# A change to a kernel

A Trainium2 kernel in raw Bass. Each change is traced through the code before it is run; then its result is given, and at the end why.

## The inputs

From the reference program:

~~~python
kernel_name = 'mk_seq_postln_d1_jaxref_r4_8a79c0'
~~~

The reference program's inputs, by name, type and shape:

~~~text
L0_attn_hidden_states: float32 [8, 1024, 256]
L0_attn_w_in: float32 [1024, 256]
L0_attn_w_conv: float32 [512, 1, 4]
L0_attn_w_xproj: float32 [96, 512]
L0_attn_w_dt: float32 [512, 64]
L0_attn_b_dt: float32 [512]
L0_attn_A_log: float32 [512, 16]
L0_attn_D: float32 [512]
L0_attn_w_out: float32 [256, 512]
L0_ffn_W_qkv: float32 [256, 768]
L0_ffn_b_qkv: float32 [768]
L0_ffn_W_gate: float32 [256, 8]
L0_ffn_b_gate: float32 [8]
L0_ffn_W_experts: float32 [8, 256, 256]
L0_ffn_b_experts: float32 [8, 256]
~~~

## The kernel

This version passes the check below. Parts that the changes do not touch are left out, as marked.

~~~python
from contextlib import ExitStack
import concourse.bass as bass
from concourse import mybir
F32 = mybir.dt.float32
BF16 = mybir.dt.bfloat16
F32R = mybir.dt.float32r
ALU = mybir.AluOpType
ACT = mybir.ActivationFunctionType
AX = mybir.AxisListType
P = 128
NB = 8
T = 1024
TT = T // P
H = 256
KH = H // P
DIN = 512
M = DIN // P
NS = 16
R = 64
KC = 4
PAD = KC - 1
HALF = 512
HEADS = 16
HD = H // HEADS
E = 8
QR = 6 * HD
# ... lines 27 to 29 left out
VC = 32
# ... lines 31 to 33 left out
def layer_norm_stats(dve, stats, ln, chain, value):
    mean_e, mean_o, dev_e, dev_o = (stats[:, :, i] for i in (1, 4, 2, 5))
    dve.tensor_tensor(ln[:, 0, :], mean_e, mean_o, ALU.add).then_inc(chain, 1)
    dve.tensor_tensor(ln[:, 2, :], mean_e, mean_o, ALU.subtract).then_inc(chain, 1)
    dve.tensor_tensor(ln[:, 1, :], dev_e, dev_o, ALU.add).then_inc(chain, 1)
    dve.wait_ge(chain, value(3))
    dve.scalar_tensor_tensor(out=ln[:, 2, :], in0=ln[:, 2, :], scalar=0.25, in1=ln[:, 2, :],
                             op0=ALU.mult, op1=ALU.mult).then_inc(chain, 1)
    dve.tensor_scalar(ln[:, 0, :], ln[:, 0, :], 0.5, None, ALU.mult).then_inc(chain, 1)
    dve.wait_ge(chain, value(4))
    return dve.scalar_tensor_tensor(out=ln[:, 1, :], in0=ln[:, 1, :], scalar=1.0 / H, in1=ln[:, 2, :],
                                    op0=ALU.mult, op1=ALU.add)
def mamba_phase(nc, d):
    with ExitStack() as ctx:
        def sb(name, shape, dt=F32):
            return ctx.enter_context(nc.sbuf_tensor(name, shape, dt))
        def sem(name):
            return ctx.enter_context(nc.semaphore(name))
        ps = ctx.enter_context(nc.psum_tensor("ps1", [P, 8, HALF], F32))
        def pair(i):
            return ps[:, 2 * i:2 * i + 2, :].rearrange("p a b -> p (a b)")
# ... lines 55 to 57 left out
        w_out = sb("w_out", [P, M, H])
# ... lines 59 to 67 left out
        x_nat = sb("x_nat", [P, TT, H])
# ... lines 69 to 131 left out
        s_ve = sem("mean_var_done")
# ... lines 133 to 170 left out
        def _(pool):
            pool.sem_inc(s_zc, 4)
# ... lines 173 to 176 left out
            for m in range(M):
                pool.tensor_scalar(d_diag[:, m, :], ident[:, :], d_col[:, m:m + 1], None, ALU.mult).then_inc(s_const, 1)
            pool.wait_ge(s_a, 1)
            pool.tensor_scalar(a_col[:, :, :], a_col[:, :, :], -1.0, None, ALU.mult).then_inc(s_const, 1)
            pool.wait_ge(s_const, CONSTS)
            def conv_pool(b):
# ... lines 183 to 185 left out
                for j in range(KC):
                    tap = sp_x[:, j % 2, :] if j else conv[m]
                    weight = w_conv[:, m, j:j + 1].broadcast_to([P, T])
                    mult = pool.tensor_tensor(tap, h_raw[:, m, j:j + T], weight, ALU.mult)
                    if j:
                        mult.then_inc(s_cvp, 1)
                        pool.wait_ge(s_cvp, at + (2 * j - 1))
                        pool.tensor_tensor(conv[m], conv[m], tap, ALU.add).then_inc(s_cvp if j < KC - 1 else s_cvpd, 1)
                        if j < KC - 1:
                            pool.wait_ge(s_cvp, at + 2 * j)
            def softplus_pool(b):
# ... lines 197 to 199 left out
                pool.tensor_tensor(sp_d[m], sp_e[m], ones, ALU.add).then_inc(s_spp, 1)
# ... lines 201 to 206 left out
                pool.tensor_tensor(sp_d[m], sp_l[m], sp_d[m], ALU.add).then_inc(s_spp, 1)
                pool.wait_ge(s_spp, b * 4 + 4)
                pool.wait_ge(s_relu, b * M + (m + 1))
                pool.tensor_tensor(delta[:, m, :], delta[:, m, :], sp_d[m], ALU.add).then_inc(s_dlp, 1)
            with pool.Fori(0, NB) as b:
                conv_pool(b)
                softplus_pool(b)
                for m in range(M):
# ... lines 215 to 218 left out
                    pool.tensor_tensor(u[:, m, :], delta[:, m, :], hs[:, m, :], ALU.mult).then_inc(s_u, 1)
                for mp in range(M // 2):
                    with pool.Fori(0, NS // 2) as n2:
                        for k in range(2):
                            i = b * UNITS + n2 * 2 + (mp * NS + k)
                            for mi in range(2):
# ... lines 225 to 227 left out
                                pool.tensor_tensor(zC[:, mi, :], z[:, mi, :], c_rows[:, k, :], ALU.mult).then_inc(s_zc, 1)
        @block.tensor
        def _(pe):
            pe.sem_inc(s_y, 2)
# ... lines 232 to 234 left out
            def rows(i, n):
                pe.wait_ge(s_dbx, i * 2 + 2)
                for half in range(2):
                    mm = pe.matmul(ps[:, 4 + half, :], sel_of(n), bc_parts[:, half * HALF:(half + 1) * HALF],
                                   start=True, stop=True)
                mm.then_inc(s_b, 1)
                pe.wait_ge(s_cs, i + 1)
                for half in range(2):
                    mm = pe.matmul(ps[:, 6 + half, :], sel_of(n + NS), bc_parts[:, half * HALF:(half + 1) * HALF],
                                   start=True, stop=True)
                mm.then_inc(s_c, 1)
            def add(i, mi, last=False):
                pe.wait_ge(s_zc, i * 2 + (mi + 5))
                for half in range(2):
                    mm = pe.matmul(ps[:, 2 * mi + half, :], ident[:, :], zC[:, mi, half * HALF:(half + 1) * HALF],
                                   start=False, stop=last, skip_group_check=True)
                mm.then_inc(s_y, 1)
            def in_proj(m, to):
                for half in range(2):
                    for k in range(KH):
                        mm = pe.matmul(ps[:, 2 * to + half, :], w_in[:, k, m * P:(m + 1) * P],
                                       xT[:, k, half * HALF:(half + 1) * HALF], start=(k == 0), stop=(k == KH - 1))
                mm.then_inc(s_in, 1)
            def out_proj(b):
                for t in range(TT):
                    for m in range(M):
                        mm = pe.matmul(ps[:, (6 if t < 4 else 4) + t % 4 // 2, (t % 2) * H:(t % 2 + 1) * H],
                                       yg[:, m, t * P:(t + 1) * P], w_out[:, m, :], start=(m == 0), stop=(m == M - 1))
                    if t % 4 == 3:
                        mm.then_inc(s_o, 1)
            def batch(b, first):
# ... lines 266 to 279 left out
                for j, m in enumerate(CONV_END):
                    pe.wait_ge(s_hs, b * M + (j + 1))
                    for half in range(2):
                        mm = pe.matmul(ps[0:R + 2 * NS, 4 + half, :], w_xp[:, m, :], hs[:, m, half * HALF:(half + 1) * HALF],
                                       start=(j == 0), stop=(j == M - 1))
                mm.then_inc(s_xp, 1)
                pe.wait_ge(s_dt, b + 1)
                for m in range(M):
# ... lines 288 to 291 left out
                    for half in range(2):
                        mm = pe.matmul(ps[:, 2 * ((m + 3) % M) + half, :], w_dt[:, m * P:(m + 1) * P],
                                       dt[:, half * HALF:(half + 1) * HALF], start=True, stop=True)
                    mm.then_inc(s_dtp, 1)
# ... lines 296 to 305 left out
                for mp in range(M // 2):
# ... lines 307 to 311 left out
                    for mi in range(2):
                        for half in range(2):
                            pe.matmul(ps[:, 2 * mi + half, :], d_diag[:, 2 * mp + mi, :],
# ... lines 315 to 321 left out
                    with pe.Fori(0, NS // 2 - 1) as n2:
                        for k in range(2):
                            n = n2 * 2 + k
                            add(i0 + n, 0)
                            rows(i0 + n + 2, n + 2)
                            add(i0 + n, 1)
                    for n in (NS - 2, NS - 1):
                        add(i0 + n, 0, n == NS - 1)
                        if not mp:
                            rows(i0 + n + 2, n + 2 - NS)
                        add(i0 + n, 1, n == NS - 1)
# ... lines 333 to 340 left out
        def _(act):
            act.sem_inc(s_cs, 1)
# ... lines 343 to 345 left out
            def gate_silu(b, m):
                act.wait_ge(s_in, b * (2 * M) + (M + m + 1))
                act.activation(s_res[:, m, :], pair(m % 2), ACT.Silu).then_inc(s_ev, 1)
# ... lines 349 to 351 left out
            def inv_std(b):
                act.wait_ge(s_ve, b + 1)
                act.activation(rstd[:, :], ln[:, 1, :], ACT.Ln, bias=eps_col[:, :]).then_inc(s_lv, 1)
                act.wait_ge(s_lv, b + 1)
                act.activation(rstd[:, :], rstd[:, :], ACT.Exp, scale=-0.5).then_inc(s_rs, 1)
            def batch(b, first):
                for j, m in enumerate(ORDER):
                    act.wait_ge(s_in, b * (2 * M) + (j + 1))
                    act.activation(h_raw[:, m, PAD:PAD + T], pair(m), ACT.Copy).then_inc(s_ev, 1)
# ... lines 361 to 367 left out
                act.activation(dt[:, :], pair(2)[0:R, :], ACT.Copy).then_inc(s_dt, 1)
                for m in range(M):
                    act.wait_ge(s_dtp, b * M + (m + 1))
                    pr = pair((m + 3) % M)
                    act.activation(sp_e[m], pr, ACT.Abs, bias=b_dt[:, m:m + 1]).then_inc(s_abs, 1)
                for m in (M - 1, 0, 1, 2):
                    act.wait_ge(s_abs, b * M + (m + 1))
                    act.activation(sp_e[m], sp_e[m], ACT.Exp, scale=-1.0).then_inc(s_exp, 1)
# ... lines 376 to 380 left out
                for mp in range(M // 2):
# ... lines 382 to 384 left out
                    with act.Fori(0, NS // 2) as n2:
                        for k in range(2):
                            i = b * UNITS + n2 * 2 + (mp * NS + k)
                            for mi in range(2):
                                m = 2 * mp + mi
                                act.wait_ge(s_z, i * 2 + (mi + 1))
                                act.activation(dA[:, mi, :], delta[:, m, :], ACT.Exp,
                                               scale=a_col[:, m, ds(n2 * 2 + k, 1)]).then_inc(s_da, 1)
                                if mi == 0:
                                    act.wait_ge(s_c, i + 1)
                                    act.wait_ge(s_zc, i * 2 + 2)
                                    act.activation(c_rows[:, k, :], pair(3), ACT.Copy).then_inc(s_cs, 1)
                    if mp == 0 and not first:
                        inv_std(b - 1)
# ... lines 399 to 401 left out
            inv_std(NB - 1)
        @block.vector
        def _(dve):
            dve.sem_inc(s_z, 2)
            dve.sem_inc(s_dbx, 2)
            dve.wait_ge(s_w, WEIGHTS)
            dve.wait_ge(s_const, CONSTS)
            def conv_dve(b):
                for j, m in enumerate(ORDER[1:]):
                    dve.wait_ge(s_ev, b * (2 * M) + (j + 2))
                    dve.tensor_scalar(conv[m], h_raw[:, m, 0:T], w_conv[:, m, 0:1], None, ALU.mult).then_inc(s_cv, 1)
                    for tap in range(1, KC):
                        dve.wait_ge(s_cv, b * ((M - 1) * (KC - 1)) + (j * (KC - 1) + tap))
                        dve.scalar_tensor_tensor(out=conv[m], in0=h_raw[:, m, tap:tap + T], scalar=w_conv[:, m, tap:tap + 1],
                                                 in1=conv[m], op0=ALU.mult, op1=ALU.add)\
                           .then_inc(s_cv if tap < KC - 1 else s_cvd, 1)
            def split_bc(b):
                dve.wait_ge(s_xp, b + 1)
                bc = pair(2)[R:R + 2 * NS, :]
# ... lines 421 to 429 left out
            def softplus_end(b):
                for m in range(M):
                    dve.wait_ge(s_abs, b * M + (m + 1))
                    dve.tensor_scalar(delta[:, m, :], pair((m + 3) % M), b_dt[:, m:m + 1], 0.0, ALU.add, ALU.max).then_inc(s_relu, 1)
                tiles = M - 1
                st = b * (3 * tiles)
                for m in range(tiles):
                    dve.wait_ge(s_exp, b * M + (m + 2))
                    dve.tensor_scalar(sp_d[m], sp_e[m], 1.0, -1.0, ALU.add, ALU.add).then_inc(s_spc, 1)
# ... lines 439 to 441 left out
                for m in range(tiles):
                    dve.wait_ge(s_spc, st + (tiles + m + 1))
                    dve.wait_ge(s_ln, b * M + (m + 2))
                    dve.tensor_tensor(sp_d[m], sp_l[m], sp_d[m], ALU.add).then_inc(s_spc, 1)
                    dve.wait_ge(s_spc, st + (2 * tiles + m + 1))
                    dve.wait_ge(s_relu, b * M + (m + 1))
                    dve.tensor_tensor(delta[:, m, :], delta[:, m, :], sp_d[m], ALU.add).then_inc(s_dl, 1)
            def residual(b):
                dve.wait_ge(s_xn, (b + 1) * 16)
                for i in range(2):
                    dve.wait_ge(s_o, b * 2 + (i + 1))
                    to = x_nat[:, 4 * i:4 * i + 4, :].rearrange("p t h -> p (t h)")
                    dve.tensor_tensor(to, to, pair(3 - i), ALU.add).then_inc(s_r, 1)
# ... lines 455 to 458 left out
                layer_norm_stats(dve, stats, ln, s_lns, lambda k: b * (TT + 5) + (TT + k)).then_inc(s_ve, 1)
            def ln_out(b):
                dve.wait_ge(s_rs, b + 1)
                for t in range(TT):
                    dve.tensor_scalar(x_nat[:, t, :], x_nat[:, t, :], ln[:, 0, t:t + 1], rstd[:, t:t + 1],
                                      ALU.subtract, ALU.mult).then_inc(s_x1, 1)
            def scan(b, mp, n):
# ... lines 466 to 468 left out
                for mi in range(2):
                    dve.wait_ge(s_z, i * 2 + (mi + 1))
                    dve.tensor_tensor(dBx[:, mi, :], u[:, 2 * mp + mi, :], pair(2), ALU.mult).then_inc(s_dbx, 1)
                for mi in range(2):
# ... lines 473 to 475 left out
                    dve.tensor_tensor_scan(z[:, mi, :], dA[:, mi, :], dBx[:, mi, :], 0.0,
                                           ALU.mult, ALU.add).then_inc(s_z, 1)
            def gate(b, mp):
                dve.wait_ge(s_y, b * (M * NS) + ((mp + 1) * 2 * NS + 2))
                for mi in range(2):
                    dve.tensor_tensor(yg[:, 2 * mp + mi, :], s_res[:, 2 * mp + mi, :], pair(mi), ALU.mult).then_inc(s_yg, 1)
# ... lines 482 to 504 left out
def attention_phase(nc, d):
    with ExitStack() as ctx:
        def sb(name, shape, dt=F32):
            return ctx.enter_context(nc.sbuf_tensor(name, shape, dt))
        def sem(name):
            return ctx.enter_context(nc.semaphore(name))
        ps = ctx.enter_context(nc.psum_tensor("ps2", [P, 8, HALF], F32))
        def pair(i):
            return ps[:, 2 * i:2 * i + 2, :].rearrange("p a b -> p (a b)")
        GV = H + E
        QUARTERS = P // VC
        w_qk = sb("w_qk", [P, 2, KH, 2 * H], F32R)
        w_vg = sb("w_vg", [P, 2, KH, GV], F32R)
        w_e = sb("w_e", [P, 2, KH, E * H], F32R)
        b_e = sb("b_e", [E, H])
# ... lines 520 to 522 left out
        low = sb("low", [P, E, E])
        eps_col = sb("eps_col2", [P, 1])
        x_in = sb("x_in", [P, TT, H])
        acc = sb("acc", [P, TT, H])
        x1T = sb("x1T", [P, 2, KH, T], F32R)
        qk_parts = sb("qk_parts", [P, 3, 2, T], BF16)
        q_st = sb("q_st", [QM, HEADS, T], BF16)
        k_st = sb("k_st", [QM, HEADS, T], BF16)
        v_all = sb("v_all", [P, TT, H])
        v_h = sb("v_h", [P, TT, VC])
        gate = sb("gate", [P, TT, E])
        g_one = sb("g_one", [P, 3, TT])
        comb = sb("comb", [P, TT, E])
        neg_max = sb("neg_max", [P, TT])
        m_rest = sb("m_rest", [P, 2, TT])
        m_bf = sb("m_bf", [P, 2, TT], BF16)
        m_parts = sb("m_parts", [P, 3, TT])
        m_rows = sb("m_rows", [3 * TT, P], BF16)
# ... lines 541 to 546 stand in the diff
        o_sb = sb("o_sb", [P, T // QUARTERS])
        r_sum = sb("r_sum", [P, 2, QUARTERS, 1])
        att = sb("att", [P, TT, H])
        stats = sb("stats2", [P, TT, 6])
        ln = sb("ln2", [P, 3, TT])
        rstd = sb("rstd2", [P, TT])
        s_wq = sem("qk_weights_loaded")
        s_w = sem("weights_loaded2")
        s_const = sem("constants_ready2")
        s_wh = sem("weights_high_part")
        s_ws = sem("weights_split")
        s_x = sem("x1_loaded")
        s_xh = sem("x1T_high_part")
        s_xt = sem("x1_transposed")
        s_xte = sem("x1T_ready")
        s_qk = sem("qk_proj_done")
        s_sp = sem("qk_split_step")
        s_parts = sem("qk_parts_done")
        s_qst = (sem("qk_parts_stored_even"), sem("qk_parts_stored_odd"))
        s_stk = sem("stacks_loaded")
        s_v = sem("v_gate_proj_done")
        s_ve = sem("v_gate_taken")
        s_g = sem("gate_step")
        s_gl = sem("gate_logits_shifted")
        s_ge = sem("gate_exp_done")
        s_rk = sem("gate_ranked")
        s_cb = sem("combine_done")
# ... lines 574 to 581 stand in the diff
        s_mx = sem("max_done")
        s_ms = sem("max_split_step")
        s_mp = sem("max_parts_done")
        s_mt = sem("max_transposed")
        s_mr = sem("max_rows_ready")
        s_md = sem("max_rows_stacked")
        s_st = sem("scoresT_ready")
        s_p = sem("probs_ready")
        s_vh = sem("v_head_ready")
        s_pv = sem("pv_tile_done")
        s_o = sem("o_taken")
        s_ot = sem("o_transposed")
        s_rc = sem("row_sum_inverted")
        s_nm = sem("head_normalised")
        s_at = sem("attention_added")
        s_lns = sem("ln2_step")
        s_mv = sem("mean_var_done2")
        s_lv = sem("log_var_done2")
        s_rs = sem("rstd_done2")
        s_y = sem("out_tile_done")
        s_done = sem("out_stored")
# ... lines 603 to 611 stand in the diff
        def _(sp):
            def load_x(b):
                sp.dma_start(x_in[:, :, :], d["x1"][ds(b, 1)].rearrange("o (t p) h -> p (o t) h", p=P)).then_inc(s_x, 16)
            load_x(0)
            sp.dma_start(ident[:, :], d["ident"]).then_inc(s_wq, 16)
            sp.dma_start(raw_qk, d["w_qk"].rearrange("(k p) n -> p k n", p=P)).then_inc(s_wq, 16)
            sp.dma_start(b_qk[:, :], d["b_qk"]).then_inc(s_wq, 16)
            for dst, src in ((raw_vg, d["w_vg"]), (raw_e, d["w_e"])):
                sp.dma_start(dst, src.rearrange("(k p) n -> p k n", p=P)).then_inc(s_w, 16)
            for dst, src in ((b_e, d["b_e"]), (b_vg, d["b_vg"].broadcast_to([P, GV]))):
                sp.dma_start(dst[:, :], src).then_inc(s_w, 16)
            sp.dma_start(low[:, :, :], d["low"]).then_inc(s_w, 16)
            sp.sem_inc(s_done, 16)
            sp.sem_inc(s_md, 16)
            sp.sem_inc(s_qst[0], 16)
            sp.sem_inc(s_qst[1], 16)
# ... lines 628 to 632 left out
            def load_stacks(b):
                sp.wait_ge(s_qst[0], (b + 1) * (16 * KH) + 16)
                sp.wait_ge(s_qst[1], (b + 1) * (16 * KH) + 16)
                for j in range(6):
                    for stack, part, first in ((q_st, QPART[j], 0), (k_st, KPART[j], H)):
                        sp.dma_start(stack[j * HD:(j + 1) * HD, :, :],
                                     d["qk"][part, first:first + H, :].rearrange("(h r) t -> r h t", r=HD)).then_inc(s_stk, 16)
            def max_rows(b, h):
                sp.wait_ge(s_mr, b * HEADS + h + 2)
                for part in range(3):
                    sp.dma_start(q_st[QR + part:QR + part + 1, ds(h, 1), :].rearrange("p o (c q) -> p (o c) q", q=P),
                                 m_rows[part * TT:(part + 1) * TT, :]).then_inc(s_md, 16)
            def store_out(b):
                sp.wait_ge(s_y, (b + 1) * TT)
                sp.dma_start(d["out"][ds(b, 1)].rearrange("o (t p) h -> p (o t) h", p=P), att[:, :, :]).then_inc(s_done, 16)
            store_parts(0)
# ... lines 649 to 655 stand in the diff
                store_parts(b + 1)
                sp.wait_ge(s_p, (b + 1) * (HEADS * 2 * TT) + 2)
                load_stacks(b + 1)
                store_out(b)
            with sp.Fori(0, HEADS) as h:
                max_rows(NB - 1, h)
            store_out(NB - 1)
            sp.wait_ge(s_done, (NB + 1) * 16)
# ... lines 664 to 669 stand in the diff
            pool.wait_ge(s_const, 2)
            pool.memset(v_h[:, :, HD:HD + 1], 1.0).then_inc(s_const, 1)
# ... lines 672 to 677 stand in the diff
                        pool.wait_ge(s_pv, (b * HEADS + h) * TT + last)
                        pool.tensor_copy(v_h[:, first:last, 0:HD], v_all[:, first:last, ds(h * HD, HD)]).then_inc(s_vh, 1)
        @block.tensor
        def _(pe):
            pe.wait_ge(s_wq, 16 * 3)
            def head(stack, rows, h, first, n):
                return stack[0:rows, ds(h, 1), first:first + n].rearrange("p o c -> p (o c)")
            def scores(b, h, qt, half):
                g = b * HEADS + h
                if half == 0:
                    pe.wait_ge(s_mx, g * TT + (qt + 1))
                mm = pe.matmul(ps[:, 2 * (qt % 2) + half, :], head(q_st, QR, h, qt * P, P),
                               head(k_st, QR, h, half * HALF, HALF), start=True, stop=True)
                if half == 1:
                    mm.then_inc(s_sc, 1)
            def turn_max(b, h, normalised):
                pe.wait_ge(s_nm, normalised + 1)
                pe.wait_ge(s_mp, b * HEADS + h + 1)
                pe.transpose(ps[0:3 * TT, 7, 0:P], m_parts[:, :, :].rearrange("p c t -> p (c t)"), ident[:, :]).then_inc(s_mt, 1)
            def scores_t(b, h, kt, half):
                g = b * HEADS + h
# ... lines 699 to 701 left out
                pe.matmul(ps[:, 4 + half, :], head(k_st, QM, h, kt * P, P),
                          head(q_st, QM, h, half * HALF, HALF), start=True, stop=True).then_inc(s_st, 1)
            def weigh_v(b, h, kt):
                g = b * HEADS + h
# ... lines 706 to 711 left out
                for j in range(QUARTERS):
                    mm = pe.matmul(ps[VC * j:VC * (j + 1), 6, 0:n], v_h[:, kt, :], probs[:, kt, j * n:(j + 1) * n],
                                   start=(kt == 0), stop=(kt == TT - 1), skip_group_check=True)
                mm.then_inc(s_pv, 1)
            def turn_o(b, h, turned=False):
                g = b * HEADS + h
# ... lines 718 to 720 left out
                pe.wait_ge(s_nm, g + 1)
                for i in range(2):
                    mm = pe.transpose(ps[:, 7, i * P:(i + 1) * P], o_sb[:, i * P:(i + 1) * P], ident[:, :])
                mm.then_inc(s_ot, 1)
            def turn_x(b, k):
                pe.wait_ge(s_x, (b + 1) * 16)
                pe.wait_ge(s_mx, b * (HEADS * TT) + 2)
                for t in range(TT):
                    mm = pe.transpose(ps[:, 2 * k + t // 4, (t % 4) * P:(t % 4 + 1) * P],
                                      x_in[:, t, k * P:(k + 1) * P], ident[:, :])
                mm.then_inc(s_xt, 1)
            def qk_proj(b, mt, half):
# ... lines 733 to 736 left out
                for i, (k, w, x) in enumerate(TERMS):
                    mm = pe.matmul(ps[:, 2 * (mt % 2) + half, :], w_qk[:, w, k, mt * P:(mt + 1) * P],
                                   x1T[:, x, k, half * HALF:(half + 1) * HALF], start=(i == 0), stop=(i == len(TERMS) - 1))
                if half == 1:
                    mm.then_inc(s_qk, 1)
            def v_proj(b, t):
                if t < 4:
                    pe.wait_ge(s_parts, b * (2 * KH) + (3 + t // 2))
                else:
                    pe.wait_ge(s_ve, b * TT + (t - 3))
                for i, (k, w, x) in enumerate(TERMS):
                    mm = pe.matmul(ps[:, t % 4, 0:GV], x1T[:, x, k, t * P:(t + 1) * P], w_vg[:, w, k, :],
                                   start=(i == 0), stop=(i == len(TERMS) - 1))
                mm.then_inc(s_v, 1)
            def step(b, h, before, ahead, front):
                turned = ahead or h == HEADS - PRE
                for kt in range(TT):
                    for half in range(2):
                        scores_t(b, h, kt, half)
                        if ahead:
                            scores(b, h + PRE, kt, half)
                    if before and kt < 2:
                        weigh_v(b, h - 1, 5 + kt)
                    if before and kt == 1:
                        weigh_v(b, h - 1, TT - 1)
                    if kt >= 3:
                        weigh_v(b, h, kt - 3)
                    if turned and kt == 3:
                        turn_max(b, h + 1, b * HEADS + h - 1 if before else b * HEADS)
                    if before and kt == 6:
                        turn_o(b, h - 1, turned)
# ... lines 768 to 774 stand in the diff
                step(b, HEADS - 2, True, False, {} if not more else
                     {0: [(turn_x, (0,))], 1: [(turn_x, (1,))], 3: [(qk_proj, (0, 0))], 4: [(qk_proj, (0, 1))],
                      5: [(qk_proj, (1, 0))], 6: [(qk_proj, (1, 1))]})
                step(b, HEADS - 1, True, False, {} if not more else
                     {0: [(qk_proj, (2, 0))], 1: [(qk_proj, (2, 1))], 2: [(qk_proj, (3, 0))], 3: [(qk_proj, (3, 1))]})
                for kt in range(5, TT):
                    weigh_v(b, HEADS - 1, kt)
                if more:
# ... lines 783 to 801 stand in the diff
                            for half in range(2):
# ... lines 803 to 816 stand in the diff
                        mm.then_inc(s_eb, 1)
            for k in range(KH):
                turn_x(0, k)
            pe.wait_ge(s_ws, 1)
            for mt in range(2 * KH):
                for half in range(2):
                    qk_proj(0, mt, half)
            pe.wait_ge(s_ws, 3)
            pe.wait_ge(s_w, WEIGHTS)
            for t in range(4):
                v_proj(0, t)
            pe.wait_ge(s_const, CONSTS)
            experts(0)
            with pe.Fori(0, NB - 1) as b:
                heads(b, True)
                experts(b + 1)
            heads(NB - 1, False)
        @block.scalar
        def _(act):
            act.sem_inc(s_p, 2)
            act.sem_inc(s_mr, 1)
            act.sem_inc(s_o, 1)
            act.wait_ge(s_w, WEIGHTS)
            act.wait_ge(s_const, CONSTS)
            def exp_unit(b, h, kt, half):
                g = b * HEADS + h
                act.wait_ge(s_st, g * (2 * TT) + (2 * kt + half + 1))
                act.wait_ge(s_pv, g * TT + (kt + 1))
                act.activation(probs[:, kt, half * HALF:(half + 1) * HALF], ps[:, 4 + half, :], ACT.Exp,
                               scale=HD ** -0.5).then_inc(s_p, 1)
            def take_o(b, h):
                g = b * HEADS + h
                act.wait_ge(s_pv, g * TT + 2 * TT)
                act.wait_ge(s_ot, g + 1)
                act.activation(o_sb[:, :], ps[:, 6, 0:T // QUARTERS], ACT.Copy).then_inc(s_o, 1)
            def take_max(b, h):
                g = b * HEADS + h
                act.wait_ge(s_mt, g + 1)
                act.wait_ge(s_md, g * 48 + 16)
                act.activation(m_rows[:, :], ps[0:3 * TT, 7, 0:P], ACT.Copy).then_inc(s_mr, 1)
            def step(b, h, before, turned):
                for kt in range(TT):
                    for half in range(2):
                        exp_unit(b, h, kt, half)
                        if before and kt == 2 and half == 0:
                            take_o(b, h - 1)
                        if turned and kt == 4 and half == 0:
                            take_max(b, h + 1)
            def heads(b):
                step(b, 0, False, True)
                with act.Fori(1, HEADS - 1) as h:
                    step(b, h, True, True)
                step(b, HEADS - 1, True, False)
                take_o(b, HEADS - 1)
            def inv_std(b):
                act.wait_ge(s_mv, b + 1)
# ... lines 873 to 895 stand in the diff
            dve.wait_ge(s_wq, 16 * 3)
            def split_weights(i, parts, raw):
                dve.tensor_copy(parts[:, 0, :, :], raw).then_inc(s_wh, 1)
                dve.wait_ge(s_wh, i + 1)
                dve.tensor_tensor(parts[:, 1, :, :], raw, parts[:, 0, :, :], ALU.subtract).then_inc(s_ws, 1)
            def take_x(b, k):
                dve.wait_ge(s_xt, b * KH + (k + 1))
                dve.tensor_copy(x1T[:, 0, k, :], pair(k)).then_inc(s_xh, 1)
                dve.wait_ge(s_xh, b * KH + (k + 1))
                dve.tensor_tensor(x1T[:, 1, k, :], pair(k), x1T[:, 0, k, :], ALU.subtract).then_inc(s_xte, 1)
            def split_qk(b, mt):
                at = b * (2 * KH * 3) + mt * 3
                bias = b_qk[:, mt:mt + 1]
                part = [qk_parts[:, i, mt % 2, :] for i in range(3)]
                dve.wait_ge(s_qk, b * (2 * KH) + (mt + 1))
                dve.wait_ge(s_qst[mt % 2], b * (16 * KH) + (16 * (mt // 2) + 16))
                dve.tensor_scalar(part[0], pair(mt % 2), bias, None, ALU.add).then_inc(s_sp, 1)
                dve.wait_ge(s_sp, at + 1)
                dve.scalar_tensor_tensor(out=pair(mt % 2), in0=pair(mt % 2), scalar=bias, in1=part[0],
                                         op0=ALU.add, op1=ALU.subtract).then_inc(s_sp, 1)
                dve.wait_ge(s_sp, at + 2)
                dve.tensor_copy(part[1], pair(mt % 2)).then_inc(s_sp, 1)
                dve.wait_ge(s_sp, at + 3)
                dve.tensor_tensor(part[2], pair(mt % 2), part[1], ALU.subtract).then_inc(s_parts, 1)
            def split_max(b, h, stage):
                g = b * HEADS + h
# ... lines 922 to 938 left out
            def take_max(b, h, qt, before):
                if before and qt < 4:
                    split_max(b, h - 1, qt)
                    if qt == 0:
                        dve.wait_ge(s_ms, (b * HEADS + h - 1) * 4 + 2)
                dve.wait_ge(s_sc, (b * HEADS + h) * TT + (qt + 1))
                dve.tensor_reduce(neg_max[:, qt:qt + 1], pair(qt % 2), AX.X, ALU.max, negate=True).then_inc(s_mx, 1)
            def normalise(b, h):
                g = b * HEADS + h
                o = ps[:, 7, 0:2 * P].rearrange("p (i j c) -> p i j c", i=2, c=VC)
                to = att[:, :, ds(h * HD, HD)].rearrange("p (j i) c -> p i j c", i=2)
# ... lines 950 to 952 left out
                dve.tensor_tensor(to, o[:, :, :, 0:HD], r_sum[:, :, :, :].broadcast_to([P, 2, QUARTERS, HD]),
                                  ALU.mult).then_inc(s_nm, 1)
            def step(b, h, before):
                for qt in range(TT):
                    take_max(b, h + PRE, qt, True)
                    if qt == TT - 1 and before:
                        normalise(b, h - 1)
            def heads(b, more):
                dve.wait_ge(s_done, (b + 1) * 16)
                step(b, 0, False)
                with dve.Fori(1, HEADS - PRE) as h:
                    step(b, h, True)
                for stage in range(4):
                    split_max(b, HEADS - 1, stage)
                if more:
                    take_x(b + 1, 0)
                    take_x(b + 1, 1)
                    split_qk(b + 1, 0)
                normalise(b, HEADS - 3)
                if more:
                    for mt in (1, 2, 3):
                        split_qk(b + 1, mt)
                normalise(b, HEADS - 2)
                if more:
                    for t in range(4):
                        take_v(b + 1, t)
# ... lines 979 to 985 stand in the diff
                    dve.wait_ge(s_at, b * 4 + (t // 2 + 1))
                    dve.bn_stats(stats[:, t, :], att[:, t, :]).then_inc(s_lns, 1)
            def ln_stats(b):
                dve.wait_ge(s_lns, b * (TT + 5) + TT)
                layer_norm_stats(dve, stats, ln, s_lns, lambda k: b * (TT + 5) + (TT + k)).then_inc(s_mv, 1)
            def ln_out(b):
                dve.wait_ge(s_rs, b + 1)
                for t in range(TT):
                    dve.tensor_scalar(att[:, t, :], att[:, t, :], ln[:, 0, t:t + 1], rstd[:, t:t + 1],
                                      ALU.subtract, ALU.mult).then_inc(s_y, 1)
            def take_v(b, t):
                dve.wait_ge(s_v, b * TT + (t + 1))
                v = ps[:, t % 4, :]
                dve.tensor_tensor(v_all[:, t, :], v[:, 0:H], b_vg[:, 0:H], ALU.add)
                dve.tensor_tensor(gate[:, t, :], v[:, H:GV], b_vg[:, H:GV], ALU.add).then_inc(s_ve, 1)
            def experts(b, late):
# ... lines 1002 to 1004 left out
                dve.wait_ge(s_ve, (b + 1) * TT)
                dve.tensor_reduce(g_one[:, 0, :], gate[:, :, :], AX.X, ALU.max).then_inc(s_g, 1)
                dve.wait_ge(s_g, at + 1)
                dve.tensor_tensor(gate[:, :, :], gate[:, :, :], g_one[:, 0, :].unsqueeze(2).broadcast_to([P, TT, E]),
                                  ALU.subtract).then_inc(s_gl, 1)
                dve.wait_ge(s_ge, b + 1)
                dve.tensor_reduce(g_one[:, 1, :], gate[:, :, :], AX.X, ALU.add).then_inc(s_g, 1)
                dve.wait_ge(s_g, at + 2)
                dve.reciprocal(g_one[:, 2, :], g_one[:, 1, :]).then_inc(s_g, 1)
                dve.wait_ge(s_g, at + 3)
                dve.tensor_tensor(gate[:, :, :], gate[:, :, :], g_one[:, 2, :].unsqueeze(2).broadcast_to([P, TT, E]),
                                  ALU.mult).then_inc(s_g, 1)
                dve.wait_ge(s_g, at + 4)
                other = gate[:, :, :].unsqueeze(2).broadcast_to([P, TT, E, E])
                own = gate[:, :, :].unsqueeze(3).broadcast_to([P, TT, E, E])
                dve.tensor_tensor(g_cmp[:, 0, :, :, :], other, own, ALU.is_equal).then_inc(s_g, 1)
                dve.tensor_tensor(g_cmp[:, 1, :, :, :], other, own, ALU.is_gt)
                dve.wait_ge(s_g, at + 5)
                dve.tensor_tensor(g_cmp[:, 0, :, :, :], g_cmp[:, 0, :, :, :],
                                  low[:, :, :].unsqueeze(1).broadcast_to([P, TT, E, E]), ALU.mult).then_inc(s_g, 1)
                dve.wait_ge(s_g, at + 6)
                dve.tensor_tensor(g_cmp[:, 0, :, :, :], g_cmp[:, 0, :, :, :], g_cmp[:, 1, :, :, :], ALU.add).then_inc(s_g, 1)
                dve.wait_ge(s_g, at + 7)
                dve.tensor_reduce(g_cmp[:, 1, :, :, 0], g_cmp[:, 0, :, :, :], AX.X, ALU.add).then_inc(s_rk, 1)
# ... lines 1029 to 1070 stand in the diff
            for mt in range(2 * KH):
                split_qk(0, mt)
            dve.wait_ge(s_w, WEIGHTS)
            split_weights(1, w_vg, raw_vg)
            split_weights(2, w_e, raw_e)
            dve.wait_ge(s_const, CONSTS)
            for t in range(4):
                take_v(0, t)
            experts(0, None)
            with dve.Fori(0, NB - 1) as b:
                heads(b, True)
                experts(b + 1, b)
            heads(NB - 1, False)
            for i in range(4):
                add_experts(NB - 1, 2 * i, 2 * i + 2)
                ln_sums(NB - 1, 2 * i, 2 * i + 2)
            ln_stats(NB - 1)
# ... lines 1088 to 1091 left out
def kernel(**inputs):
# ... lines 1093 to 1105 left out
    low = np.broadcast_to(np.tril(np.ones((E, E), np.float32), -1), (P, E, E))
    arrays = {
# ... lines 1108 to 1113 left out
        "w_qk": qkv[:, 0:2 * H], "w_vg": np.concatenate([qkv[:, 2 * H:], a["L0_ffn_W_gate"]], axis=1),
        "b_qk": bq[0:2 * H].reshape(2 * KH, P).T, "b_vg": np.concatenate([bq[2 * H:], a["L0_ffn_b_gate"]])[None, :],
        "w_e": a["L0_ffn_W_experts"].transpose(1, 0, 2).reshape(H, E * H), "b_e": a["L0_ffn_b_experts"],
# ... lines 1117 to 1124 left out
    d["out"] = nc.dram_tensor("out", (NB, T, H), F32, kind="ExternalOutput").ap()
    d["x1"] = nc.dram_tensor("x1_scratch", (NB, T, H), F32, kind="Internal").ap()
# ... lines 1127 to 1130 left out
~~~

## The check

Each version is built for the chip and then run in the instruction-level simulator with its race detector on. The run must end, and the outputs must be finite and agree with the reference within bounds. A version can fail by a data race, a semaphore race, a deadlock, NaN or inf, wrong values, a read of memory that it has not written, or a refusal by the build. The simulator fills memory that was never written with NaN and refuses most reads of bytes that still belong to an earlier tile. The race detector takes semaphore waits and drains, with what follows from them, as order. Queue order serves between TensorE's matmuls and transposes, except in the row-tile case below; on another engine it does not order a compute instruction's write after an earlier compute instruction's read, whatever the distance. It also counts as data races, when nothing orders them, two engines on one PSUM bank and 32-partition quadrant, reads included; two matmuls from different row tiles of one tiling mode into one bank and quadrant; and two Pool instructions in which different Q7 cores both read or both write the same 16 partitions, the cores being counted from each operand's start partition. A wait on an engine's compute instruction covers its earlier compute instructions. Most reads of SBUF or PSUM bytes last written under another tensor's name are refused, padding included.

## Change 1, to the kernel above

~~~diff
--- before.py
+++ after.py
@@ -541,6 +541,7 @@
         probs = sb("probs", [P, TT, T])
         g_cmp = probs[:, 0, :].rearrange("p (s t e f) -> p s t e f", s=2, t=TT, e=E)
         combT = probs[0:E, 1, :]
+        scaled = probs[:, 2, :].rearrange("p (s e n) -> p s e n", s=2, e=2)
         raw_e = probs[:, 0:4, :].rearrange("p t n -> p (t n)").rearrange("p (k n) -> p k n", k=KH)
         raw_qk = probs[:, 4, :].rearrange("p (k n) -> p k n", k=KH)
         raw_vg = probs[:, 5, 0:KH * GV].rearrange("p (k n) -> p k n", k=KH)
@@ -574,8 +575,11 @@
         s_cbt = sem("combine_transposed")
         s_cbe = sem("combT_ready")
         s_ex = sem("expert_pair_done")
+        s_es = sem("expert_first_added")
         s_ea = sem("expert_pair_added")
-        s_es = sem("expert_first_added")
+        s_ec = sem("expert_pair_scaled")
+        s_pa = sem("scaled_expert_added")
+        s_fa = sem("expert_sums_joined")
         s_eb = sem("expert_bias_done")
         s_eba = sem("expert_bias_added")
         s_sc = sem("scores_ready")
@@ -603,9 +607,10 @@
         WEIGHTS = 16 * 5
         CONSTS = 4
         PRE = 2
-        EBANKS = 3
         EU = TT * E // 2
-        EARLY = tuple(u for u in range(EU - PRE * TT * 5 // 4, EU) if u % 5)
+        EARLY = EU - PRE * TT
+        EBANK = tuple((u + 4) % 8 if u < 8 else 4 + u % 3 for u in range(EU))
+        EPREV = tuple(max((v for v in range(u) if EBANK[v] == EBANK[u]), default=None) for u in range(EU))
         TERMS = tuple((k, w, x) for k in range(KH) for w, x in ((0, 0), (0, 1), (1, 0)))
         block = ctx.enter_context(nc.Block())
         @block.sync
@@ -649,7 +654,7 @@
             load_stacks(0)
             with sp.Fori(0, NB - 1) as b:
                 max_rows(b, 0)
-                sp.wait_ge(s_ea, (b + 1) * EU + EBANKS)
+                sp.wait_ge(s_fa, (b + 1) * TT)
                 load_x(b + 1)
                 with sp.Fori(1, HEADS) as h:
                     max_rows(b, h)
@@ -664,6 +669,7 @@
         @block.gpsimd
         def _(pool):
             pool.sem_inc(s_pv, TT)
+            pool.sem_inc(s_pa, 4)
             pool.memset(k_st[QR:QM, :, :], 1.0).then_inc(s_const, 1)
             pool.wait_ge(s_const, 1)
             pool.memset(v_h[:, :, HD:VC], 0.0).then_inc(s_const, 1)
@@ -672,6 +678,15 @@
             pool.memset(eps_col[:, :], EPS).then_inc(s_const, 1)
             pool.wait_ge(s_const, CONSTS)
             with pool.Fori(0, NB) as b:
+                for i in range(EU // 2):
+                    to = x_in[:, i // 2, :]
+                    done = b * EU + 2 * i + 4
+                    pool.wait_ge(s_ec, b * (EU // 2) + (i + 1))
+                    if i == EU // 4:
+                        pool.wait_ge(s_eba, b * 4 + 2)
+                    for e in range(2):
+                        pool.wait_ge(s_pa, done + e)
+                        pool.tensor_tensor(to, to, scaled[:, i % 2, e, :], ALU.add).then_inc(s_pa, 1)
                 with pool.Fori(0, HEADS) as h:
                     pool.wait_ge(s_ve, (b + 1) * TT)
                     for first, last in ((0, 5), (5, TT)):
@@ -768,7 +783,8 @@
                     for work, args in front.get(kt, ()):
                         work(b + 1, *args)
             def heads(b, more):
-                pe.wait_ge(s_ea, (b + 1) * EU + EBANKS)
+                used(b, EU - 2)
+                used(b, EU - 1)
                 step(b, 0, False, True, {})
                 with pe.Fori(1, HEADS - PRE) as h:
                     step(b, h, True, True, {})
@@ -783,19 +799,26 @@
                     for t in range(4):
                         v_proj(b + 1, t)
                 turn_o(b, HEADS - 1)
+            def used(b, u):
+                pe.wait_ge(s_ec if u % 2 else s_ea, b * (EU // 2) + (u // 2 + 1))
             def experts(b):
                 for t in range(4, TT):
                     v_proj(b, t)
                 for t in range(TT):
                     for e2 in range(E // 2):
                         u = t * (E // 2) + e2
-                        pe.wait_ge(s_ea, b * EU + (u + 1))
+                        if EPREV[u] is not None:
+                            used(b, EPREV[u])
+                        if u == 3:
+                            pe.wait_ge(s_nm, b * HEADS + 1)
+                        if u == 4:
+                            pe.wait_ge(s_ve, (b + 1) * TT)
                         for i, (k, w, x) in enumerate(TERMS):
-                            mm = pe.matmul(ps[:, 4 + u % EBANKS, :], x1T[:, x, k, t * P:(t + 1) * P],
+                            mm = pe.matmul(ps[:, EBANK[u], :], x1T[:, x, k, t * P:(t + 1) * P],
                                            w_e[:, w, k, e2 * 2 * H:(e2 + 1) * 2 * H], start=(i == 0), stop=(i == len(TERMS) - 1))
                         mm.then_inc(s_ex, 1)
-                        if u in EARLY:
-                            unit = EARLY.index(u)
+                        if u >= EARLY:
+                            unit = u - EARLY
                             if unit == 0:
                                 pe.wait_ge(s_stk, (b + 1) * (12 * 16))
                                 pe.wait_ge(s_eba, (b + 1) * 4)
@@ -803,14 +826,17 @@
                                 scores(b, unit // TT, unit % TT, half)
                             if unit == TT + 4:
                                 turn_max(b, 0, b * HEADS)
-                    if t == 0:
+                    if t == 1:
                         pe.wait_ge(s_cb, b + 1)
-                        pe.wait_ge(s_ve, (b + 1) * TT)
+                        used(b, 4)
+                        used(b, 5)
                         for q in range(TT):
                             mm = pe.transpose(ps[0:E, q // 4, (q % 4) * P:(q % 4 + 1) * P], comb[:, q, :], ident[:, :])
                         mm.then_inc(s_cbt, 1)
-                    if t == 1:
+                    if t == 2:
                         pe.wait_ge(s_cbe, b + 1)
+                        used(b, 6)
+                        used(b, 7)
                         for q in range(TT):
                             mm = pe.matmul(ps[:, q // 2, (q % 2) * H:(q % 2 + 1) * H], combT[:, q * P:(q + 1) * P],
                                            b_e[:, :], start=True, stop=True)
@@ -873,23 +899,34 @@
                 act.activation(rstd[:, :], ln[:, 1, :], ACT.Ln, bias=eps_col[:, :]).then_inc(s_lv, 1)
                 act.wait_ge(s_lv, b + 1)
                 act.activation(rstd[:, :], rstd[:, :], ACT.Exp, scale=-0.5).then_inc(s_rs, 1)
-            def gates(b):
+            def experts(b, late):
                 act.wait_ge(s_gl, b + 1)
                 act.activation(gate[:, :, :], gate[:, :, :], ACT.Exp).then_inc(s_ge, 1)
-                act.wait_ge(s_cbt, b + 1)
-                act.activation(combT, pair(0)[0:E, :], ACT.Copy).then_inc(s_cbe, 1)
-            gates(0)
-            take_max(0, 0)
+                act.wait_ge(s_cb, b + 1)
+                for u in range(1, EU, 2):
+                    i = u // 2
+                    act.wait_ge(s_ex, b * EU + (u + 1))
+                    act.wait_ge(s_pa, b * EU + (2 * i + 2))
+                    for e in range(2):
+                        mul = act.activation(scaled[:, i % 2, e, :], ps[:, EBANK[u], e * H:(e + 1) * H], ACT.Copy,
+                                             scale=comb[:, u // 4, 2 * (u % 4) + e:2 * (u % 4) + e + 1])
+                    mul.then_inc(s_ec, 1)
+                    if u == 7:
+                        act.wait_ge(s_cbt, b + 1)
+                        act.activation(combT, pair(0)[0:E, :], ACT.Copy).then_inc(s_cbe, 1)
+                    if u == 17 and late is not None:
+                        inv_std(late)
+                    if u == EU - 3:
+                        take_max(b, 0)
+                act.wait_ge(s_pa, (b + 1) * EU + 4)
+            experts(0, None)
             with act.Fori(0, NB - 1) as b:
                 heads(b)
-                gates(b + 1)
-                inv_std(b)
-                take_max(b + 1, 0)
+                experts(b + 1, b)
             heads(NB - 1)
             inv_std(NB - 1)
         @block.vector
         def _(dve):
-            dve.sem_inc(s_ea, EBANKS)
             dve.sem_inc(s_mx, 2)
             dve.sem_inc(s_ot, 1)
             dve.sem_inc(s_nm, 1)
@@ -979,7 +1016,8 @@
                 normalise(b, HEADS - 1)
             def add_experts(b, first, last):
                 dve.wait_ge(s_nm, (b + 1) * HEADS + 1)
-                dve.wait_ge(s_ea, (b + 1) * EU + EBANKS)
+                dve.wait_ge(s_fa, (b + 1) * TT)
+                dve.wait_ge(s_eba, (b + 1) * 4)
                 dve.tensor_tensor(att[:, first:last, :], att[:, first:last, :], acc[:, first:last, :], ALU.add).then_inc(s_at, 1)
             def ln_sums(b, first, last):
                 for t in range(first, last):
@@ -1029,42 +1067,55 @@
                 dve.wait_ge(s_rk, b + 1)
                 dve.scalar_tensor_tensor(out=comb[:, :, :], in0=g_cmp[:, 1, :, :, 0], scalar=1.5, in1=gate[:, :, :],
                                          op0=ALU.is_lt, op1=ALU.mult).then_inc(s_cb, 1)
+                def join(t):
+                    dve.wait_ge(s_pa, b * EU + (4 * t + 8))
+                    dve.wait_ge(s_ea, b * (EU // 2) + (2 * t + 2))
+                    if t in (2, 3):
+                        dve.wait_ge(s_eba, (b + 1) * 4)
+                    dve.tensor_tensor(acc[:, t, :], acc[:, t, :], x_in[:, t, :], ALU.add).then_inc(s_fa, 1)
                 for t in range(TT):
                     if late is not None and t < 4:
                         add_experts(late, 2 * t, 2 * t + 2)
-                    for e in range(E):
-                        u = t * (E // 2) + e // 2
-                        if e % 2 == 0:
+                    for e2 in range(E // 2):
+                        u = t * (E // 2) + e2
+                        if e2 % 2 == 0:
+                            i = b * (EU // 2) + u // 2
+                            bank = ps[:, EBANK[u], :]
                             dve.wait_ge(s_ex, b * EU + (u + 1))
-                            if late is not None and e == 0:
-                                dve.wait_ge(s_at, late * 4 + (t // 2 + 1))
-                            if e:
-                                dve.wait_ge(s_ea, b * EU + (u + EBANKS))
-                            elif t == 2:
-                                dve.wait_ge(s_eba, (b + 1) * 4)
+                            if e2 == 0:
+                                if late is not None:
+                                    dve.wait_ge(s_at, late * 4 + (t // 2 + 1))
+                                dve.wait_ge(s_cb, b + 1)
+                                dve.tensor_scalar(acc[:, t, :], bank[:, 0:H], comb[:, t, 0:1], None, ALU.mult).then_inc(s_es, 1)
                             else:
-                                dve.wait_ge(s_cb, b + 1)
-                        else:
-                            dve.wait_ge(s_es, b * EU + (u + 1))
-                        dve.scalar_tensor_tensor(out=acc[:, t, :], in0=ps[:, 4 + u % EBANKS, (e % 2) * H:(e % 2 + 1) * H],
-                                                 scalar=comb[:, t, e:e + 1], in1=(acc if e else x_in)[:, t, :],
-                                                 op0=ALU.mult, op1=ALU.add).then_inc(s_ea if e % 2 else s_es, 1)
-                        if u in EARLY and e % 2 == 0:
-                            unit = EARLY.index(u)
+                                dve.wait_ge(s_ea, i)
+                                dve.scalar_tensor_tensor(out=acc[:, t, :], in0=bank[:, 0:H], scalar=comb[:, t, 2 * e2:2 * e2 + 1],
+                                                         in1=acc[:, t, :], op0=ALU.mult, op1=ALU.add).then_inc(s_es, 1)
+                        if u >= EARLY:
+                            unit = u - EARLY
                             take_max(b, unit // TT, unit % TT, unit >= TT)
+                        if e2 % 2 == 0:
+                            dve.wait_ge(s_es, i + 1)
+                            dve.scalar_tensor_tensor(out=acc[:, t, :], in0=bank[:, H:2 * H], scalar=comb[:, t, 2 * e2 + 1:2 * e2 + 2],
+                                                     in1=acc[:, t, :], op0=ALU.mult, op1=ALU.add).then_inc(s_ea, 1)
                     if t < 4 and late is not None:
                         ln_sums(late, 2 * t, 2 * t + 2)
-                    if t == 1:
+                    if t == 3:
+                        if late is not None:
+                            ln_stats(late)
                         dve.wait_ge(s_eb, b + 1)
-                        for i in range(4):
-                            if i == 0:
-                                dve.wait_ge(s_ea, b * EU + (8 + EBANKS))
-                            to = (x_in if i else acc)[:, 2 * i:2 * i + 2, :].rearrange("p t h -> p (t h)")
-                            dve.tensor_tensor(to, to, ps[:, i, :], ALU.add).then_inc(s_eba, 1)
-                    if t == 3 and late is not None:
-                        ln_stats(late)
-                    if t == 4 and late is not None:
+                        for k in (2, 3, 0, 1):
+                            if k < 2:
+                                dve.wait_ge(s_ea, b * (EU // 2) + 8)
+                                if k == 0:
+                                    dve.wait_ge(s_fa, b * TT + 2)
+                            to = (x_in if k > 1 else acc)[:, 2 * k:2 * k + 2, :].rearrange("p t h -> p (t h)")
+                            dve.tensor_tensor(to, to, ps[:, k, :], ALU.add).then_inc(s_eba, 1)
+                    if t:
+                        join(t - 1)
+                    if t == 5 and late is not None:
                         ln_out(late)
+                join(TT - 1)
             split_weights(0, w_qk, raw_qk)
             for k in range(KH):
                 take_x(0, k)
~~~

### Trace

1. Hunks in order.
- `scaled` = `probs[:, 2, :]`, [P,2,2,256].
- Semaphores `s_ec`, `s_pa`, `s_fa` are added.
- `EBANKS` is removed. `EARLY` = 32−16 = 16. `EBANK` = 4,5,6,7,0,1,2,3 for u<8, then 4+u%3. `EPREV` is the previous unit on the same bank.
- SP's `load_x(b+1)` waits on `s_fa`.
- Pool seeds `s_pa` with 4 and adds scaled pairs into `x_in`.
- PE `heads` and `experts` use `used()`. The transposes move to t==1, the bias matmuls to t==2.
- ACT gets `experts`, scaling odd units.
- DVE does even units into `acc`, then `join`.

2. Bank map. u=8→6, 9→4, 10→5, 11→6, 12→4, up to 30→4, 31→5. `EPREV`: 8→2, 9→0, 10→1, 11→8, 12→9, 13→10, 31→28. Every later unit has the unit three before it. Even u waits for a unit of odd parity, through `used`, with target u//2+1. For unit 2: `s_ea` ≥ 16b+2. DVE increments `s_ea` once per even unit, so the second increment is unit 2. For unit 3: `s_ec` ≥ 2 is its second increment. These agree.

3. First use of banks 4..7 by units 0..3 has no `EPREV`. Who used banks 4,5,6 before, for b+1? `scores_t` writes 4/5 and ACT's `exp_unit` reads them; bank 6 is read by ACT `take_o(b, 15)`. PE's `turn_o(b, HEADS-1)` precedes `experts(b+1)`. Its printed part waits on `s_nm`; lines 718 to 720 are left out, and they must carry the wait on `s_o`, since `turn_o` reads `o_sb`. `take_o` follows all `exp_unit` on ACT and a wait covers earlier instructions. Bank 7: `normalise(b, 15)` reads it; u==3 waits `s_nm` ≥ 16(b+1)+1 in batch b+1, seed 1 plus 16(b+1) increments. That closes bank 7. For b=0 the wait is 1, the seed.

4. Banks 0..3 at u=4..7: `v_proj` t=4..7 outputs are read by `take_v`; u==4 waits `s_ve` ≥ 8(b+1). DVE's `take_v` for 4..7 lies in left-out lines 1002–1004, before `dve.wait_ge(s_ve, (b + 1) * TT)`. Closed.

5. Transposes after u=7 (t==1) write banks 0 and 1, partitions 0–7. Units 4 (bank 0) and 5 (bank 1) are waited. ACT's copy of `pair(0)` waits `s_cbt`, then increments `s_cbe`. The bias matmuls (t==2, after u=11) wait `s_cbe`, `used` 6 and 7, and write banks 0..3. ACT's copy is placed after u==7's scaling. Is there a cycle? ACT u=7 needs `s_ex` ≥ 8, which PE issues before the transposes; PE then waits units 4 and 5, which need DVE t=1 and ACT u=5. No cycle. PE u=8 waits unit 2; u=9 unit 0; u=11 unit 8, done by DVE at t=2. DVE reaches t=2 after t=1 and `join(0)`.

6. `join(0)` waits `s_pa` ≥ 32b+8. Seed 4, and each i gives 2; tile 0 has i=0,1, hence 4+4=8. Pool needs `s_ec` 1 and 2, units 1 and 3. Fine. `join(1)` at the end of t=2 needs `s_pa` ≥ 12, i=2,3, units 5 and 7. Fine.

7. Pool waits: `done` = 32b+2i+4. For i=0, e=0: ≥4, the seed; e=1: ≥5, the first add. i=1, e=0: ≥6. Consecutive adds are chained. At i==8 (tile 4) Pool waits `s_eba` ≥ 4b+2. The bias order is k=2,3,0,1, so the first two increments are `x_in` tiles 4..7. Closed for write order between DVE and Pool.

8. ACT `scaled` slot reuse: unit i waits `s_pa` ≥ 32b+2i+2. For i=2 that is 6: seed 4 plus the i=0 pair's two adds = 6. Slot 0 is free then; for i=3, 8. Correct. At i=0 the wait is 2, below the seed. In batch b+1, i=0: 32b+34, with 32b+36 already assured by ACT's closing `s_pa` ≥ 32(b+1)+4.

9. Are `probs` bytes shared? Slot 2 is also `raw_e` (rows 0–3). `split_weights(2, w_e, raw_e)` on DVE precedes `take_v(0)`, and ACT's writes follow `s_gl`, `s_cb`. The closing wait keeps `exp_unit` off slot 2 while Pool reads. At batch end, PE's `weigh_v` reads probs kt=2 for head 15; ACT's `scaled` write waits `s_ex` from later matmuls, PE order. `g_cmp` in row 0 and `combT` in row 1: `experts(b+1)` writes row 0 after `s_ve`, which follows PE `v_proj` t=7, after all `weigh_v`. Row 1 follows `s_cbt`. `combT` next written by `exp_unit(kt=1)`: its `s_st` follows the bias matmuls on PE, and matmuls complete in order. Closed.

10. PSUM banks in the early scores. From u=16 `scores` uses `pair(qt%2)`, banks 0..3. PE waits `s_eba` ≥ 4(b+1) at unit 0, after which DVE is done with the bias. Units 4..7 were consumed under `used`. Unit index 16..31 gives 16 = PRE·TT scores, all qt of heads 0 and 1. `turn_max` at unit 12 (u=28) writes bank 7; its wait is `s_mp`, from DVE's `split_max(b,0,·)` during h=1, qt<4, units 8..11. Closed; unit 3 in bank 7 was read by ACT u=3. Is that ordered before `turn_max`? No EPREV covers unit 3 (bank 7 is not reused by experts). PE waited later `s_ec` counts: u=12 waits unit 9 (`s_ec` 5), which covers unit 3. Closed.

11. ACT's `take_max(b,0)` stands after u=29: `s_mt` needs PE's turn after u=28, before u=29's matmul? The turn is issued within u=28's body, so before. It waits DVE units up to u=27, which need `s_ex` 27; ACT has served 27. `s_md` ≥ 48g+16 depends on SP's earlier rows. No cycle.

12. DVE at t=3: bias waits `s_eb` (PE after u=11), then k=0 waits `s_ea` ≥ 16b+8 (eight evens, units 0..14, t=3 done) and `s_fa` ≥ 8b+2, joins 0 and 1, both issued by the end of t=2. k=1 covers `acc` tiles 2, 3, whose joins wait `s_eba`. In k=2,3 DVE adds to `x_in` tiles 4..7, with those tiles read by no one concurrently; the earlier `turn_x` PE reads precede. PE needs u=12..15 for DVE's t=3: u=12 waits unit 9, fine, and PE does not wait `s_eba` until after u=16.

13. Does Pool at i=8 wait on `s_eba`, reached after DVE t=3? ACT at i=10 waits Pool i=8; PE u=16 waits 13 and DVE t=3 needs units up to 14. No cycle. `s_eba` also gets a wait from Pool at 4b+2: only DVE increments it.

14. `inv_std(late)` after ACT u==17 waits `s_mv` from `ln_stats`, at DVE t=3. DVE t=3 needs nothing past ACT u=15. `ln_out` at t==5 needs `s_rs`: ACT reaches it after u=17 (PE issues u=17 after unit 14). DVE units 16 and 18 at t=4 proceed. Closed. `ln` is rewritten a batch later.

15. `add_experts(late)` waits `s_fa` ≥ 8(late+1), satisfied by the previous batch's joins, reads `acc` two tiles at a time. At t=0 acc tiles 0,1 are overwritten after `s_at` ≥ 4late+1. At t=4, `s_at` 3; tiles 4,5 added at t=2. `acc` k=0 bias touches tiles 0–1, k=1 tiles 2–3, added already. Closed.

16. `load_x(b+1)` waits `s_fa` ≥ 8(b+1): join(7) read `x_in[7]` last, and the earlier joins waited Pool. DMA overwrites `x_in` after all reads. Pool in b+1 needs x_in loaded: its `s_ec` wait follows PE's `turn_x` wait on `s_x`. Transitively ordered.

17. `comb` lifetime: DVE rewrites `comb` for b+1 after reading it; ACT's reads for batch b end before `s_ec` 16(b+1). DVE's join(7) waits `s_pa`, which followed. PE's transpose reads are before `s_cbt`→`s_cbe`→bias→`s_eb`, waited on by DVE. `s_gl`, `s_ge` and `s_cb` cover `gate`.

18. Question: do PE and `used(b, EU-2/EU-1)` at `heads` free banks 4, 5, 6? Units 30 (bank 4), 31 (5), 29 (6): `s_ec` 16(b+1) covers 29 and 31, `s_ea` covers 30. Closed. Pool's `tensor_tensor` on fp32 SBUF, in-place over all 128 partitions, reads the same per-core partitions; ACT reading PSUM with a [P,1] scale is legal. `s_es` wait is i+1 after one increment per even unit; `s_ea` at e2=2 waits i. For e2=0 of tile t, `acc` has no earlier writer outstanding but the previous batch's. PE's `used` counts have single incrementers.

19. Semaphore count and SBUF hardly grow (three semaphores, no bytes). `s_pa` receives increments only from Pool, seed included. Values: one final sum = x + experts + bias, with tiles 4..7 bias through `x_in` and 0..3 through `acc`. Complete.

20. The riskiest access is ACT's reuse of `scaled` against Pool's adds, closed by `act.wait_ge(s_pa, b * EU + (2 * i + 2))`. No fault stands on the printed lines; the forecast is a pass.

Verdict before the run: it passes the check (chance of passing: 80 in 100).

### Result

The version passed the check.

## Why change 1 passed

A near version deadlocked:

~~~text
DeadlockException: Deadlock detected!
simulate(): machine quiescent with 6 timeline(s) still parked — deadlock:
  Core 0: DVE waits for an instruction of its own.
  The program has branches, so an instruction said to be still to come may never run.
  Core 0: DVE is stuck at I-5913 (TensorTensor, kernel.py:1113): expert_sums_joined (Sem173) is 2 and must be >= 3. DVE I-5916 (TensorTensor, kernel.py:1075) would add 1, but comes 2 instructions after this wait, on the same engine; 13 more instructions would add to it.
[cut]
~~~

From that version to this one:

~~~diff
--- before.py
+++ after.py
@@ -1071,5 +1071,5 @@
                     dve.wait_ge(s_pa, b * EU + (4 * t + 8))
                     dve.wait_ge(s_ea, b * (EU // 2) + (2 * t + 2))
-                    if t == 3:
+                    if t in (2, 3):
                         dve.wait_ge(s_eba, (b + 1) * 4)
                     dve.tensor_tensor(acc[:, t, :], acc[:, t, :], x_in[:, t, :], ALU.add).then_inc(s_fa, 1)
@@ -1108,6 +1108,6 @@
                             if k < 2:
                                 dve.wait_ge(s_ea, b * (EU // 2) + 8)
-                                if k == 1:
-                                    dve.wait_ge(s_fa, b * TT + 3)
+                                if k == 0:
+                                    dve.wait_ge(s_fa, b * TT + 2)
                             to = (x_in if k > 1 else acc)[:, 2 * k:2 * k + 2, :].rearrange("p t h -> p (t h)")
                             dve.tensor_tensor(to, to, ps[:, k, :], ALU.add).then_inc(s_eba, 1)
~~~

The place where the near version broke is the bias step in DVE's `t == 3` trip. The loop `for k in (2, 3, 0, 1)` runs before `if t: join(t - 1)`. When it starts, only `join(0)` and `join(1)` have been issued in that batch, so `s_fa` can be at most `b * TT + 2`. The passing code asks for exactly that: `if k == 0: dve.wait_ge(s_fa, b * TT + 2)`, and k = 0 touches `acc` tiles 0 and 1.

For k = 1 (tiles 2 and 3) the order is reversed: the bias comes first. `join(2)` and `join(3)` are held by `if t in (2, 3): dve.wait_ge(s_eba, (b + 1) * 4)`.

The near version put `dve.wait_ge(s_fa, b * TT + 3)` before k = 1. The third increment is `join(2)`, which stands after the loop on the same queue. The message shows this: `expert_sums_joined` "is 2 and must be >= 3", and I-5916, which would add 1, "comes 2 instructions after this wait, on the same engine". By the numbering of the diff, kernel.py:1113 is the bias `tensor_tensor` and kernel.py:1075 is the `tensor_tensor` in `join`; the next one on the queue is `join(2)`.

The rule comes from the code and the message: an in-order engine cannot pass a wait that only its own later instruction meets. The Trainium skill's PSUM page calls the VectorE queue strict FIFO.

On a chip. No chip run of this version is shown, and a pass in the simulator leaves that open.

The trace in hindsight. The forecast was right. Step 12 decided it: it counted joins 0 and 1 as issued by the end of t = 2, and noted that tiles 2 and 3 have joins that wait on `s_eba`.

Step 2 is false at "Even u waits for a unit of odd parity": unit 8 is even and waits for unit 2, which is even. The claim holds for even units from 10 up. Step 15 is loose where it has `acc` tiles 0 and 1 overwritten at t = 0: tile 0 is overwritten at t = 0 and tile 1 at t = 1, both after the same `s_at` count.

Step 3 guessed at left-out lines ("they must carry the wait on `s_o`"), and step 4 placed `take_v` in left-out lines. The pass is consistent with both, but those lines stay unseen. Step 20 named the `scaled` slots as the riskiest access; the near run broke at the bias and join order instead.

To carry over. When sums are joined one loop trip late on the same in-order engine, count how many joins are already issued at each wait on the join semaphore, and check that tiles joined later are made to wait for the bias instead.
